# Prologue rescheduling: bias placement, first-batch residual work, and layer-3 product order and waits

A Trainium2 kernel in raw Bass, reviewed for correctness before it was run.

## The reference

~~~python
import numpy as np
import jax
import jax.numpy as jnp
def _softmax(x, axis=-1):
    return jax.nn.softmax(x, axis=axis)
def _gelu(x):
    return jax.nn.gelu(x, approximate=True)
def _silu(x):
    return jax.nn.silu(x)
def _sigmoid(x):
    return jax.nn.sigmoid(x)
def _layernorm(x, axis=-1, eps=1e-05):
    m = jnp.mean(x, axis=axis, keepdims=True)
    v = jnp.var(x, axis=axis, keepdims=True)
    return (x - m) / jnp.sqrt(v + eps)
def _scatter_add(tgt, idx, src, axis=0):
    return tgt.at[idx].add(src)
def _segment_sum(src, seg, n):
    return jax.ops.segment_sum(src, seg, n)
kernel_name = 'mk_cond_resid_d4_seqx_r8_a96619'
def setup_inputs(seed: int=0):
    np.random.seed(seed)
    _w = jnp.asarray
    def _rec_inputs():
        import jax
        import jax.numpy as jnp
        _rk = jax.random.key(seed)
        x = -0.000125 + 0.9999 * jax.random.normal(jax.random.fold_in(_rk, 1), (8, 128, 512), jnp.float32)
        _lenS = 128 - jax.random.randint(jax.random.fold_in(_rk, 7), (8,), 0, max(1, 128 // 4) + 1, jnp.int32)
        _lenS2 = 128 - jax.random.randint(jax.random.fold_in(_rk, 8), (8,), 0, max(1, 128 // 4) + 1, jnp.int32)
        itok_B_6_15 = jax.random.randint(jax.random.fold_in(_rk, 11), (8,), 6, 16, jnp.int32)
        itok_B_3_7 = jax.random.randint(jax.random.fold_in(_rk, 12), (8,), 3, 8, jnp.int32)
        itok_B_1_14 = jax.random.randint(jax.random.fold_in(_rk, 13), (8,), 1, 15, jnp.int32)
        condB_coeff = 0.00219231 + 0.0100837 * jax.random.normal(jax.random.fold_in(_rk, 14), (8,), jnp.float32)
        _validS = jnp.arange(128)[None, :] < _lenS[:, None]
        _validS2 = jnp.arange(128)[None, :] < _lenS2[:, None]
        _causal = jnp.tril(jnp.ones((128, 128), dtype=bool))
        mask_Bx4096x4096_ik1 = jnp.where(jnp.ones((8, 512, 512), dtype=bool), 1, 0).astype(jnp.int32)
        return (x, itok_B_6_15, itok_B_3_7, itok_B_1_14, condB_coeff, mask_Bx4096x4096_ik1)
    x, itok_B_6_15, itok_B_3_7, itok_B_1_14, condB_coeff, mask_Bx4096x4096_ik1 = _rec_inputs()
    def _L0_cond_setup():
        import jax, jax.numpy as jnp
        import numpy as np
        B, S, D_IN, D_OUT = (4, 256, 512, 512)
        RANK, MAX_LORAS = (16, 32)
        key = jax.random.key(seed)
        ks = jax.random.split(key, 6)
        x = jax.random.normal(ks[0], (B, S, D_IN), dtype=jnp.float32)
        adapter_ids = jax.random.randint(ks[1], (B,), 0, MAX_LORAS)
        base_weight = jax.random.normal(ks[2], (D_OUT, D_IN), dtype=jnp.float32) * D_IN ** (-0.5)
        base_bias = jax.random.normal(ks[3], (D_OUT,), dtype=jnp.float32) * 0.01
        lora_A_w = jax.random.normal(ks[4], (MAX_LORAS, RANK, D_IN), dtype=jnp.float32) * D_IN ** (-0.5)
        lora_B_w = jax.random.normal(ks[5], (MAX_LORAS, D_OUT, RANK), dtype=jnp.float32) * RANK ** (-0.5)
        return {'x': x, 'adapter_ids': adapter_ids, 'base_weight': base_weight, 'base_bias': base_bias, 'lora_A_w': lora_A_w, 'lora_B_w': lora_B_w}
    _L0_cond_all = _L0_cond_setup()
    _L0_cond_in = {k: v for k, v in _L0_cond_all.items() if k in ('base_weight', 'base_bias', 'lora_A_w', 'lora_B_w')}
    del _L0_cond_all
    def _L1_cond_setup():
        import jax, jax.numpy as jnp
        import numpy as np
        MAX_LORAS, OUT, IN = (8, 512, 512)
        B, S = (4, 256)
        key = jax.random.key(seed)
        k1, k2, k3 = jax.random.split(key, 3)
        x = jax.random.normal(k1, (B, S, IN), dtype=jnp.float32)
        weight = jax.random.normal(k2, (MAX_LORAS, OUT, IN), dtype=jnp.float32) * 0.02
        adapter_ids = jax.random.randint(k3, (B,), 0, MAX_LORAS, dtype=jnp.int32)
        return {'x': x, 'weight': weight, 'adapter_ids': adapter_ids}
    _L1_cond_all = _L1_cond_setup()
    _L1_cond_in = {k: v for k, v in _L1_cond_all.items() if k in ('weight',)}
    del _L1_cond_all
    def _L2_cond_setup():
        import jax, jax.numpy as jnp
        import numpy as np
        B, S, D_IN = (8, 256, 512)
        A, D_OUT = (16, 512)
        key = jax.random.key(seed)
        k1, k2, k3 = jax.random.split(key, 3)
        x = jax.random.normal(k1, (B, S, D_IN), dtype=jnp.float32)
        weight = jax.random.normal(k2, (A, D_OUT, D_IN), dtype=jnp.float32) * 0.02
        adapter_ids = jax.random.randint(k3, (B,), 0, A, dtype=jnp.int64)
        return {'x': x, 'weight': weight, 'adapter_ids': adapter_ids}
    _L2_cond_all = _L2_cond_setup()
    _L2_cond_in = {k: v for k, v in _L2_cond_all.items() if k in ('weight',)}
    del _L2_cond_all
    def _L3_cond_setup():
        import jax, jax.numpy as jnp
        import numpy as np
        B, S, D_IN, D_OUT = (4, 64, 512, 512)
        key = jax.random.key(seed)
        k1, k2, k3, k4, k5 = jax.random.split(key, 5)
        hidden_states = jax.random.normal(k1, (B, S, D_IN), dtype=jnp.float32)
        W = jax.random.normal(k2, (D_OUT, D_IN), dtype=jnp.float32) * 0.02
        b = jax.random.normal(k3, (D_OUT,), dtype=jnp.float32) * 0.02
        coeff = jax.random.normal(k4, (B,), dtype=jnp.float32) * 0.01
        mask = jax.random.randint(k5, (B, D_IN, D_OUT), 0, 2, dtype=jnp.int32)
        return {'hidden_states': hidden_states, 'W': W, 'b': b, 'coeff': coeff, 'mask': mask}
    _L3_cond_all = _L3_cond_setup()
    _L3_cond_in = {k: v for k, v in _L3_cond_all.items() if k in ('W', 'b')}
    del _L3_cond_all
    return {'x': x, 'itok_B_6_15': itok_B_6_15, 'itok_B_3_7': itok_B_3_7, 'itok_B_1_14': itok_B_1_14, 'condB_coeff': condB_coeff, 'mask_Bx4096x4096_ik1': mask_Bx4096x4096_ik1, 'L0_cond_base_weight': _L0_cond_in['base_weight'], 'L0_cond_base_bias': _L0_cond_in['base_bias'], 'L0_cond_lora_A_w': _L0_cond_in['lora_A_w'], 'L0_cond_lora_B_w': _L0_cond_in['lora_B_w'], 'L1_cond_weight': _L1_cond_in['weight'], 'L2_cond_weight': _L2_cond_in['weight'], 'L3_cond_W': _L3_cond_in['W'], 'L3_cond_b': _L3_cond_in['b']}
def reference(x, itok_B_6_15, itok_B_3_7, itok_B_1_14, condB_coeff, mask_Bx4096x4096_ik1, L0_cond_base_weight, L0_cond_base_bias, L0_cond_lora_A_w, L0_cond_lora_B_w, L1_cond_weight, L2_cond_weight, L3_cond_W, L3_cond_b):
    import jax
    import jax.numpy as jnp
    def _L0_cond_ref(x, adapter_ids, base_weight, base_bias, lora_A_w, lora_B_w):
        import jax, jax.numpy as jnp
        import numpy as np
        B, S, D_IN, D_OUT = (4, 256, 512, 512)
        RANK, MAX_LORAS = (16, 32)
        result = jnp.einsum('bsd,od->bso', x, base_weight) + base_bias
        A = lora_A_w[adapter_ids]
        Bw = lora_B_w[adapter_ids]
        h = jnp.einsum('bsd,brd->bsr', x, A)
        lora_out = jnp.einsum('bsr,bor->bso', h, Bw)
        result = result + lora_out
        return result.astype(x.dtype)
    def _L1_cond_ref(x, weight, adapter_ids):
        import jax, jax.numpy as jnp
        import numpy as np
        MAX_LORAS, OUT, IN = (8, 512, 512)
        B, S = (4, 256)
        w = weight[adapter_ids]
        return jnp.einsum('bsi,boi->bso', x, w)
    def _L2_cond_ref(x, weight, adapter_ids):
        import jax, jax.numpy as jnp
        import numpy as np
        B, S, D_IN = (8, 256, 512)
        A, D_OUT = (16, 512)
        w = weight[adapter_ids]
        return jnp.einsum('bij,bkj->bik', x, w)
    def _L3_cond_ref(hidden_states, W, b, coeff, mask):
        import jax, jax.numpy as jnp
        import numpy as np
        B, S, D_IN, D_OUT = (4, 64, 512, 512)
        output = jnp.einsum('bsi,oi->bso', hidden_states, W) + b
        sign = (2 * mask - 1).astype(hidden_states.dtype)
        diff = jnp.einsum('bsi,bio->bso', hidden_states, sign)
        return output + diff * coeff[:, None, None]
    x = x + _L0_cond_ref(x, itok_B_6_15, L0_cond_base_weight, L0_cond_base_bias, L0_cond_lora_A_w, L0_cond_lora_B_w)
    x = x + _L1_cond_ref(x, L1_cond_weight, itok_B_3_7)
    x = x + _L2_cond_ref(x, L2_cond_weight, itok_B_1_14)
    x = x + _L3_cond_ref(x, L3_cond_W, L3_cond_b, condB_coeff, mask_Bx4096x4096_ik1)
    return x
_drawn_inputs = setup_inputs
def setup_inputs(seed=0):
    import zlib
    import numpy as np
    out = dict(_drawn_inputs(seed))
    spreads = {}
    factors = {'L0_cond_base_bias': 8.0, 'L3_cond_b': 7.066}
    for name, (base, spread) in spreads.items():
        noise = np.random.default_rng([zlib.crc32(name.encode()), seed]).standard_normal(out[name].shape)
        drawn = base * np.exp(spread * noise) if base else spread * noise
        out[name] = jnp.asarray(drawn.astype(out[name].dtype))
    for name, factor in factors.items():
        out[name] = (out[name] * factor).astype(out[name].dtype)
    return out
~~~

## The kernel before

This version passed the check below.

~~~python
from contextlib import ExitStack
import concourse.bass as bass
from concourse import mybir
ALU = mybir.AluOpType
ACT = mybir.ActivationFunctionType
F32 = mybir.dt.float32
F32R = mybir.dt.float32r
I32 = mybir.dt.int32
P = 128
Q = 32
def adapter_chain(nc, x, ids_lora, ids_w1, ids_w2, coeff, mask, base_w, base_b, lora_a, lora_b, w1, w2, w3, b3, out):
    NB, S, D = x.shape
    C = D // P
    R = lora_a.shape[1]
    KB = D // Q
    assert S == P and D == P * C and 2 * R == Q and R * C <= P
    ctx = ExitStack()
    with ctx:
        def sb(name, shape, dt=F32):
            return ctx.enter_context(nc.sbuf_tensor(name, shape, dt))
        def ps(name, shape):
            return ctx.enter_context(nc.psum_tensor(name, shape, F32))
        def sem(name):
            return ctx.enter_context(nc.semaphore(name))
        ident = sb("ident", [P, P])
        ids = sb("ids", [1, 3 * NB], I32)
        coeff_all = sb("coeff_all", [P, NB])
        bias_rows = sb("bias_rows", [2, D])
        bias_hi = sb("bias_hi", [2, D], F32R)
        bias_lo = sb("bias_lo", [2, D], F32R)
        ones2 = sb("ones2", [2, P], F32R)
        bias3 = sb("bias3", [2, D], F32R)
        base_raw = sb("base_raw", [P, C, D])
        w3_raw = sb("w3_raw", [P, C, D])
        base_hi = sb("base_hi", [P, C, D], F32R)
        base_lo = sb("base_lo", [P, C, D], F32R)
        w3_hi = sb("w3_hi", [P, C, D], F32R)
        w3_lo = sb("w3_lo", [P, C, D], F32R)
        w1_raw = sb("w1_raw", [P, KB, P])
        w2_raw = sb("w2_raw", [P, KB, P])
        w1_t = sb("w1_t", [P, C, D])
        w2_t = sb("w2_t", [P, C, D])
        w1_hi = sb("w1_hi", [P, C, D], F32R)
        w1_lo = sb("w1_lo", [P, C, D], F32R)
        w2_hi = sb("w2_hi", [P, C, D], F32R)
        w2_lo = sb("w2_lo", [P, C, D], F32R)
        mask_raw = sb("mask_raw", [P, C * D], I32)
        sign = sb("sign", [P, C, D], F32R)
        a_raw = sb("a_raw", [R, D])
        lora_at = sb("lora_at", [P, C, 3, 2 * R], F32R)
        b_raw = sb("b_raw", [3 * Q, KB, R])
        b_t = sb("b_t", [3 * Q, D])
        h_stack = sb("h_stack", [P, S], F32R)
        b_stack = sb("b_stack", [P, D], F32R)
        x_n = [sb(f"x{l}_n", [P, D]) for l in range(4)]
        x_hi = [sb(f"x{l}_hi", [P, C, S], F32R) for l in range(4)]
        x_lo = [sb(f"x{l}_lo", [P, C, S], F32R) for l in range(4)]
        diff = sb("diff", [P, D])
        y_n = sb("y_n", [P, D])
        ps_31 = ps("ps_31", [P, D])
        ps_sign = ps("ps_sign", [P, D])
        ps_20 = ps("ps_20", [P, D])
        ps_xt = [ps(f"ps_xt{k}", [P, C, S]) for k in range(2)]
        ps_lora = ps("ps_lora", [P, 512])
        ps_wt = [ps(f"ps_wt{k}", [P, C, P]) for k in range(2)]
        ps_h = ps_lora[0:3 * 2 * R, 0:S]
        ps_at = ps_lora[:, S:S + C * R].rearrange("p (c r) -> p c r", c=C)
        ids_ld = [sem(f"ids{k}_ld") for k in range(3)]
        coeff_ld = sem("coeff_ld")
        bias_ld = sem("bias_ld")
        bias_put = [sem(f"bias_put{k}") for k in range(2)]
        base_ld = [sem(f"base_ld{k}") for k in range(C)]
        first_ld = [[sem(f"first{n}_ld{k}") for k in range(C)] for n in (1, 2, 3)]
        x_ld = sem("x_ld")
        x_spare_ld = sem("x_spare_ld")
        a_ld = sem("a_ld")
        b_ld = sem("b_ld")
        w1_ld = sem("w1_ld")
        w2_ld = sem("w2_ld")
        mask_ld = sem("mask_ld")
        y_st = sem("y_st")
        ident_zero = sem("ident_zero")
        ident_ok = sem("ident_ok")
        ones_ok = sem("ones_ok")
        bias_hi_ok = sem("bias_hi_ok")
        bias_lo_ok = sem("bias_lo_ok")
        base_diag_ok = sem("base_diag_ok")
        w3_diag_ok = sem("w3_diag_ok")
        unit_tp = sem("unit_tp")
        unit_hi = sem("unit_hi")
        unit_lo = sem("unit_lo")
        x_tp = [sem(f"x{l}_tp") for l in range(4)]
        x_hi_ok = [sem(f"x{l}_hi_ok") for l in range(4)]
        x_lo_ok = [sem(f"x{l}_lo_ok") for l in range(4)]
        x_ok = [None] + [sem(f"x{l}_ok") for l in range(1, 4)]
        mm = [sem(f"mm{l}") for l in range(4)]
        mm_sign = sem("mm_sign")
        a_tp = sem("a_tp")
        a_hi_ok = sem("a_hi_ok")
        a_lo_ok = sem("a_lo_ok")
        h_mm = sem("h_mm")
        h_hi_ok = sem("h_hi_ok")
        h_lo_ok = sem("h_lo_ok")
        b_tp = sem("b_tp")
        b_hi_ok = sem("b_hi_ok")
        b_lo_ok = sem("b_lo_ok")
        w1_tp = sem("w1_tp")
        w2_tp = sem("w2_tp")
        w1_hi_ok = sem("w1_hi_ok")
        w2_hi_ok = sem("w2_hi_ok")
        w1_lo_ok = sem("w1_lo_ok")
        w2_lo_ok = sem("w2_lo_ok")
        sign_ok = sem("sign_ok")
        diff_ok = sem("diff_ok")
        y_ok = sem("y_ok")
        LOOP = (4, NB)
        BASE, W1, W2, W3 = range(0, 4 * C, C)
        WARM_UP = 12
        def before(eng, s, n):
            if not isinstance(n, int) or n > 0:
                eng.wait_ge(s, n)
        def spare(l, b):
            return 3 - l if isinstance(b, int) and (l, b) in ((0, 1), (3, NB - 1)) else l
        halves = [(h * C // 2, (h + 1) * C // 2) for h in range(2)]
        def unit_bank(n):
            units = [ps_wt[0], ps_wt[1], ps_sign, ps_31]
            if n >= W2:
                units = [ps_wt[0], ps_wt[1], ps_sign] if n < W3 else [ps_wt[0], ps_sign]
            bank = units[n % C % len(units)]
            return bank[:] if bank in ps_wt else bank[:].rearrange("p (c o) -> p c o", c=C)
        def unit_after(n):
            return n - C + 1 if n < W2 else (max(W2, n - 2) if n < W3 else max(W3, n - 1))
        def layer0_bank(b):
            return ps_wt[1][:].rearrange("p c o -> p (c o)") if isinstance(b, int) and b == 2 else ps_20[:]
        def as_loaded(raw):
            return raw[:].rearrange("p k j -> p (k j)").rearrange("p (n i) -> p n i", i=D)
        block = ctx.enter_context(nc.Block())
        @block.sync
        def _(sp):
            def index(k, b, count):
                return sp.value_load(ids[0:1, bass.ds(b + k * NB, 1)], min_val=0, max_val=count - 1)
            def load_x(b):
                before(sp, x_tp[0], b)
                sp.dma_start(x_n[0][:], x[bass.ds(b, 1)].rearrange("a s d -> (a s) d")).then_inc(x_ld, 16)
            def load_lora(b):
                i = index(0, b, lora_a.shape[0])
                before(sp, a_tp, b)
                sp.dma_start(a_raw[:], lora_a[bass.ds(i, 1)].rearrange("a r d -> (a r) d")).then_inc(a_ld, 16)
                before(sp, b_tp, b)
                for q in range(3):
                    sp.dma_start(b_raw[q * Q:(q + 1) * Q],
                                 lora_b[bass.ds(i, 1)].rearrange("a (p k) r -> (a p) k r", k=KB)).then_inc(b_ld, 16)
            def load_rows(dst, src, k, s):
                sp.dma_start(dst[:, k, :], src[k * P:(k + 1) * P, :]).then_inc(s[k], 16)
            def load_first(dst, weights, n, units):
                i = index(n, 0, weights.shape[0])
                for k in units:
                    src = weights[bass.ds(i, 1), k * P:(k + 1) * P, :].rearrange("a p i -> (a p) i")
                    sp.dma_start(as_loaded(dst)[:, k, :], src).then_inc(first_ld[n - 1][k], 16)
            def load_adapter(dst, weights, k, b, tp, s):
                i = index(k, b, weights.shape[0])
                if isinstance(b, int) and b == 1:
                    sp.wait_ge(unit_tp, (W1, W2)[k - 1] + C)
                else:
                    sp.wait_ge(tp, (b - 1) * C)
                for q in range(P // Q):
                    src = weights[bass.ds(i, 1), :, q * P:(q + 1) * P]
                    sp.dma_start(dst[q * Q:(q + 1) * Q], src.rearrange("a (k r) i -> (a r) k i", r=Q)).then_inc(s, 16)
            def load_mask(b):
                before(sp, sign_ok, b)
                sp.dma_start(mask_raw[:], mask[bass.ds(b, 1)].rearrange("a (p c) o -> (a p) (c o)", c=C)).then_inc(mask_ld, 16)
            def store_y(b):
                sp.wait_ge(y_ok, b + 1)
                sp.dma_start(out[bass.ds(b, 1)].rearrange("a s d -> (a s) d"), y_n[:]).then_inc(y_st, 16)
            def put_bias(k, rows):
                sp.wait_ge(bias_lo_ok, 1)
                for n, part in enumerate((bias_hi, bias_lo)):
                    sp.dma_start(rows[n:n + 1].bitcast(F32), part[k:k + 1].bitcast(F32)).then_inc(bias_put[k], 16)
            def step(t):
                load_x(t)
                load_lora(t)
                load_adapter(w1_raw, w1, 1, t, w1_tp, w1_ld)
                load_adapter(w2_raw, w2, 2, t, w2_tp, w2_ld)
                store_y(t - 3)
                load_mask(t - 1)
            load_x(0)
            for k in range(C):
                load_rows(base_raw, base_w, k, base_ld)
            sp.wait_ge(ids_ld[0], 16)
            load_lora(0)
            sp.wait_ge(ids_ld[1], 16)
            load_first(w1_raw, w1, 1, range(0, 2))
            sp.dma_start(x_n[spare(0, 1)][:], x[1]).then_inc(x_spare_ld, 16)
            put_bias(0, b_stack[3 * Q:3 * Q + 2])
            load_first(w1_raw, w1, 1, range(2, C))
            load_lora(1)
            sp.wait_ge(ids_ld[2], 16)
            load_first(w2_raw, w2, 2, range(0, C // 2))
            load_x(2)
            load_first(w2_raw, w2, 2, range(C // 2, C))
            load_lora(2)
            load_adapter(w1_raw, w1, 1, 1, w1_tp, w1_ld)
            for k in range(C):
                load_rows(w3_raw, w3, k, first_ld[2])
            put_bias(1, bias3[:])
            load_adapter(w2_raw, w2, 2, 1, w2_tp, w2_ld)
            load_mask(0)
            load_adapter(w1_raw, w1, 1, 2, w1_tp, w1_ld)
            load_adapter(w2_raw, w2, 2, 2, w2_tp, w2_ld)
            load_mask(1)
            step(3)
            with sp.Fori(*LOOP) as t:
                step(t)
            store_y(NB - 3)
            load_mask(NB - 1)
            store_y(NB - 2)
            store_y(NB - 1)
            sp.wait_ge(y_st, 16 * NB)
        @block.gpsimd
        def _(pool):
            nc.gpsimd.memset(ident[:], 0.0).then_inc(ident_zero, 1)
            pool.wait_ge(ident_zero, 1)
            nc.gpsimd.affine_select(out=ident[:], in_=ident[:], compare_op=ALU.not_equal, fill=1.0, base=0,
                                    pattern=[[-1, P]], channel_multiplier=1).then_inc(ident_ok, 1)
            for k, v in enumerate((base_b, b3)):
                pool.dma_start(bias_rows[k:k + 1], v.rearrange("(a b) -> a b", a=1)).then_inc(bias_ld, 16)
            pool.wait_ge(ident_ok, 1)
            nc.gpsimd.memset(ones2[:].bitcast(F32), 1.0).then_inc(ones_ok, 1)
            pool.wait_ge(ones_ok, 1)
            nc.gpsimd.memset(h_stack[3 * Q:P].bitcast(F32), 1.0).then_inc(ones_ok, 1)
            pool.wait_ge(ones_ok, 2)
            pool.dma_start(coeff_all[:], coeff.rearrange("(a b) -> a b", a=1).broadcast_to([P, NB])).then_inc(coeff_ld, 16)
            def add_diag(raw, k, ok):
                v = raw[:, k, k * P:(k + 1) * P]
                nc.gpsimd.tensor_tensor(v, v, ident[:], ALU.add).then_inc(ok, 1)
                pool.wait_ge(ok, k + 1)
            def w1_rest(b, parts):
                for h in parts:
                    a, e = halves[h]
                    pool.wait_ge(w1_hi_ok, 2 * (b - 1) + h + 1)
                    nc.gpsimd.tensor_tensor(w1_lo[:, a:e], w1_t[:, a:e], w1_hi[:, a:e].bitcast(F32),
                                            ALU.subtract).then_inc(w1_lo_ok, 1)
            for k in range(C):
                pool.wait_ge(base_ld[k], 16)
                add_diag(base_raw, k, base_diag_ok)
            for k in range(C):
                pool.wait_ge(first_ld[2][k], 16)
                add_diag(w3_raw, k, w3_diag_ok)
            w1_rest(1, [0])
            w1_rest(2, [0, 1])
            w1_rest(3, [0, 1])
            with pool.Fori(*LOOP) as t:
                w1_rest(t, [0, 1])
        @block.scalar
        def _(act):
            for k, v in enumerate((ids_lora, ids_w1, ids_w2)):
                act.dma_start(ids[:, k * NB:(k + 1) * NB], v.rearrange("(a b) -> a b", a=1)).then_inc(ids_ld[k], 16)
            def units_round(dst, n, units=range(C)):
                for k in units:
                    act.wait_ge(unit_tp, n + k + 1)
                    nc.scalar.activation(dst[:, :, k * P:(k + 1) * P], unit_bank(n + k), ACT.Copy).then_inc(unit_hi, 1)
            def x_round(l, b):
                act.wait_ge(x_tp[l], b + 1)
                if spare(l, b) == l:
                    before(act, mm[l], b)
                nc.scalar.activation(x_hi[spare(l, b)][:], ps_xt[1 - l % 2][:], ACT.Copy).then_inc(x_hi_ok[l], 1)
            def w_round(dst, src, b, tp, used, ok):
                for h, (a, e) in enumerate(halves):
                    act.wait_ge(tp, C * (b - 1) + e)
                    if h == 0:
                        act.wait_ge(used, b)
                    nc.scalar.activation(dst[:, a:e], src[:, a:e], ACT.Copy).then_inc(ok, 1)
            def w1_round(b):
                w_round(w1_hi, w1_t, b, w1_tp, mm[1], w1_hi_ok)
            def w2_round(b):
                w_round(w2_hi, w2_t, b, w2_tp, mm[2], w2_hi_ok)
            def a_round(b):
                act.wait_ge(a_tp, b + 1)
                before(act, h_mm, b)
                nc.scalar.activation(lora_at[:, :, :, 0:R], ps_at.unsqueeze(2).broadcast_to([P, C, 3, R]),
                                     ACT.Copy).then_inc(a_hi_ok, 1)
            def b_round(b):
                act.wait_ge(b_tp, b + 1)
                before(act, mm[0], b)
                nc.scalar.activation(b_stack[0:3 * Q], b_t[:], ACT.Copy).then_inc(b_hi_ok, 1)
            def h_round(b):
                act.wait_ge(h_mm, b + 1)
                nc.scalar.activation(h_stack[0:3 * Q], ps_h, ACT.Copy).then_inc(h_hi_ok, 1)
            def x1_out(b):
                act.wait_ge(mm[0], b + 1)
                before(act, x_ok[2], b)
                nc.scalar.activation(x_n[1][:], layer0_bank(b), ACT.Copy).then_inc(x_ok[1], 1)
            def signs(b):
                act.wait_ge(mask_ld, 16 * (b + 1))
                before(act, mm_sign, b)
                nc.scalar.activation(sign[:].rearrange("p c o -> p (c o)"), mask_raw[:], ACT.Copy,
                                     scale=2.0, bias=-1.0).then_inc(sign_ok, 1)
            def scale_diff(b):
                act.wait_ge(mm_sign, b + 1)
                before(act, y_ok, b)
                nc.scalar.activation(diff[:], ps_sign[:], ACT.Copy,
                                     scale=coeff_all[:, bass.ds(b, 1)]).then_inc(diff_ok, 1)
            def step(t):
                x_round(1, t - 1)
                scale_diff(t - 3)
                signs(t - 2)
                x_round(0, t)
                a_round(t)
                w2_round(t - 1)
                x_round(3, t - 2)
                b_round(t)
                h_round(t)
                w1_round(t)
                x1_out(t)
                x_round(2, t - 1)
            x_round(0, 0)
            act.wait_ge(bias_ld, 2 * 16)
            nc.scalar.activation(bias_hi[:], bias_rows[:], ACT.Copy).then_inc(bias_hi_ok, 1)
            units_round(base_hi, BASE)
            a_round(0)
            b_round(0)
            h_round(0)
            x_round(0, 1)
            x1_out(0)
            units_round(w1_hi, W1)
            a_round(1)
            b_round(1)
            x_round(1, 0)
            h_round(1)
            units_round(w2_hi, W2, range(0, C // 2))
            x_round(0, 2)
            units_round(w2_hi, W2, range(C // 2, C - 1))
            a_round(2)
            units_round(w2_hi, W2, range(C - 1, C))
            b_round(2)
            x1_out(1)
            h_round(2)
            x_round(2, 0)
            x_round(1, 1)
            w1_round(1)
            signs(0)
            units_round(w3_hi, W3, range(0, 2))
            x_round(3, 0)
            units_round(w3_hi, W3, range(2, C))
            x1_out(2)
            w2_round(1)
            x_round(2, 1)
            w1_round(2)
            act.wait_ge(coeff_ld, 16)
            step(3)
            with act.Fori(*LOOP) as t:
                step(t)
            x_round(1, NB - 1)
            scale_diff(NB - 3)
            signs(NB - 2)
            w2_round(NB - 1)
            x_round(3, NB - 2)
            x_round(2, NB - 1)
            scale_diff(NB - 2)
            signs(NB - 1)
            x_round(3, NB - 1)
            scale_diff(NB - 1)
        @block.vector
        def _(dve):
            def units_rest(lo, hi, n, units=range(C)):
                for k in units:
                    dve.wait_ge(unit_hi, n + k + 1)
                    nc.vector.tensor_tensor(lo[:, :, k * P:(k + 1) * P], unit_bank(n + k),
                                            hi[:, :, k * P:(k + 1) * P].bitcast(F32), ALU.subtract).then_inc(unit_lo, 1)
            def x_rest(l, b):
                dve.wait_ge(x_hi_ok[l], b + 1)
                nc.vector.tensor_tensor(x_lo[spare(l, b)][:], ps_xt[1 - l % 2][:], x_hi[spare(l, b)][:].bitcast(F32),
                                        ALU.subtract).then_inc(x_lo_ok[l], 1)
            def w_turn(dst, raw, b, ld, used, tp, chunks=range(C)):
                dve.wait_ge(ld, 16 * (P // Q) * b)
                before(dve, used, 2 * (b - 1))
                for c in chunks:
                    nc.vector.transpose(dst[:, c, :].rearrange("p (k j) -> p k j", j=Q),
                                        raw[:].rearrange("p k (j c) -> p c k j", c=C)[:, c]).then_inc(tp, 1)
            def w1_turn(b, chunks=range(C)):
                w_turn(w1_t, w1_raw, b, w1_ld, w1_lo_ok, w1_tp, chunks)
            def w2_turn(b):
                w_turn(w2_t, w2_raw, b, w2_ld, w2_lo_ok, w2_tp)
            def w_rest(lo, t_, hi, b, hi_ok, lo_ok, parts):
                for h in parts:
                    a, e = halves[h]
                    dve.wait_ge(hi_ok, 2 * (b - 1) + h + 1)
                    nc.vector.tensor_tensor(lo[:, a:e], t_[:, a:e], hi[:, a:e].bitcast(F32), ALU.subtract).then_inc(lo_ok, 1)
            def w2_rest(b):
                w_rest(w2_lo, w2_t, w2_hi, b, w2_hi_ok, w2_lo_ok, [0, 1])
            def a_rest(b):
                dve.wait_ge(a_hi_ok, b + 1)
                nc.vector.tensor_tensor(lora_at[:, :, :, R:2 * R], ps_at.unsqueeze(2).broadcast_to([P, C, 3, R]),
                                        lora_at[:, :, :, 0:R].bitcast(F32), ALU.subtract).then_inc(a_lo_ok, 1)
            def b_turn(b):
                dve.wait_ge(b_ld, 3 * 16 * (b + 1))
                before(dve, b_lo_ok, b)
                nc.vector.transpose(b_t[:].rearrange("q (p k) -> q k p", k=KB),
                                    b_raw[:].unsqueeze(2).broadcast_to([3 * Q, KB, 2, R])).then_inc(b_tp, 1)
            def b_rest(b):
                dve.wait_ge(b_hi_ok, b + 1)
                nc.vector.tensor_tensor(b_stack[2 * Q:3 * Q], b_t[2 * Q:3 * Q], b_stack[2 * Q:3 * Q].bitcast(F32),
                                        ALU.subtract).then_inc(b_lo_ok, 1)
            def h_rest(b):
                dve.wait_ge(h_hi_ok, b + 1)
                nc.vector.tensor_tensor(h_stack[Q:2 * Q], ps_h[Q:2 * Q], h_stack[Q:2 * Q].bitcast(F32),
                                        ALU.subtract).then_inc(h_lo_ok, 1)
            def x2_out(b):
                before(dve, x_ok[3], b)
                dve.wait_ge(mm[1], b + 1)
                nc.vector.tensor_tensor(x_n[2][:], ps_31[:], x_n[1][:], ALU.add).then_inc(x_ok[2], 1)
            def x3_out(b):
                dve.wait_ge(mm[2], b + 1)
                nc.vector.tensor_tensor(x_n[3][:], ps_20[:], x_n[2][:], ALU.add).then_inc(x_ok[3], 1)
            def y_out(b):
                dve.wait_ge(diff_ok, b + 1)
                dve.wait_ge(mm[3], b + 1)
                before(dve, y_st, 16 * b)
                nc.vector.tensor_tensor(y_n[:], ps_31[:], diff[:], ALU.add).then_inc(y_ok, 1)
            def step(t):
                w2_turn(t - 1)
                x_rest(1, t - 1)
                b_turn(t)
                y_out(t - 3)
                x3_out(t - 2)
                x_rest(0, t)
                a_rest(t)
                w1_turn(t)
                x2_out(t - 1)
                x_rest(3, t - 2)
                b_rest(t)
                h_rest(t)
                w2_rest(t - 1)
                x_rest(2, t - 1)
            x_rest(0, 0)
            units_rest(base_lo, base_hi, BASE)
            dve.wait_ge(bias_hi_ok, 1)
            nc.vector.tensor_tensor(bias_lo[:], bias_rows[:], bias_hi[:].bitcast(F32), ALU.subtract).then_inc(bias_lo_ok, 1)
            a_rest(0)
            b_turn(0)
            b_rest(0)
            h_rest(0)
            x_rest(0, 1)
            units_rest(w1_lo, w1_hi, W1, range(0, C // 2))
            b_turn(1)
            a_rest(1)
            units_rest(w1_lo, w1_hi, W1, range(C // 2, C))
            b_rest(1)
            x_rest(1, 0)
            h_rest(1)
            units_rest(w2_lo, w2_hi, W2, range(0, C // 2))
            x_rest(0, 2)
            units_rest(w2_lo, w2_hi, W2, range(C // 2, C - 1))
            b_turn(2)
            a_rest(2)
            units_rest(w2_lo, w2_hi, W2, range(C - 1, C))
            x2_out(0)
            b_rest(2)
            w1_turn(1, range(0, C // 2))
            h_rest(2)
            x_rest(2, 0)
            w1_turn(1, range(C // 2, C))
            x_rest(1, 1)
            w_rest(w1_lo, w1_t, w1_hi, 1, w1_hi_ok, w1_lo_ok, [1])
            x3_out(0)
            w2_turn(1)
            units_rest(w3_lo, w3_hi, W3, range(0, 2))
            x_rest(3, 0)
            x2_out(1)
            units_rest(w3_lo, w3_hi, W3, range(2, C))
            w2_rest(1)
            x_rest(2, 1)
            w1_turn(2)
            step(3)
            with dve.Fori(*LOOP) as t:
                step(t)
            w2_turn(NB - 1)
            x_rest(1, NB - 1)
            y_out(NB - 3)
            x3_out(NB - 2)
            x_rest(3, NB - 2)
            x2_out(NB - 1)
            w2_rest(NB - 1)
            x_rest(2, NB - 1)
            x3_out(NB - 1)
            y_out(NB - 2)
            x_rest(3, NB - 1)
            y_out(NB - 1)
        @block.tensor
        def _(pe):
            def units_turn(raw, n, ready, units=range(C)):
                for k in units:
                    pe.wait_ge(*ready(k))
                    before(pe, unit_lo, unit_after(n + k))
                    bank = unit_bank(n + k)
                    for c in range(C):
                        last = nc.tensor.transpose(bank[:, c, :], raw[:, k, c:D:C], ident[:])
                    last.then_inc(unit_tp, 1)
            def x_turn(l, b):
                if l > 0:
                    pe.wait_ge(x_ok[l], b + 1)
                elif not isinstance(b, int) or b > 1:
                    pe.wait_ge(x_ld, 16 * b)
                else:
                    pe.wait_ge((x_ld, x_spare_ld)[b], 16)
                rows = spare(0, b) if l == 0 else l
                if l == 0 and isinstance(b, int) and b == 1:
                    pe.wait_ge(x_lo_ok[0], 1)
                for c in range(C):
                    last = nc.tensor.transpose(ps_xt[1 - l % 2][:, c, :], x_n[rows][:, c:D:C], ident[:])
                last.then_inc(x_tp[l], 1)
            def a_turn(b):
                if isinstance(b, int):
                    pe.wait_ge(a_ld, 16 * (b + 1))
                for c in range(C):
                    last = nc.tensor.transpose(ps_at[:, c, :], a_raw[:, c:D:C], ident[0:R, 0:R])
                last.then_inc(a_tp, 1)
            def products(dst, x, hi, lo, chunks=range(C), closes=True):
                for c in chunks:
                    nc.tensor.matmul(dst, x_hi[x][:, c], hi[:, c], start=(c == 0), stop=False)
                    nc.tensor.matmul(dst, x_hi[x][:, c], lo[:, c], start=False, stop=False)
                    last = nc.tensor.matmul(dst, x_lo[x][:, c], hi[:, c], start=False, stop=(closes and c == C - 1))
                return last
            def first_layer0():
                pe.wait_ge(unit_hi, BASE + C)
                pe.wait_ge(x_lo_ok[0], 1)
                for c in range(C):
                    nc.tensor.matmul(ps_20[:], x_hi[0][:, c], base_hi[:, c], start=(c == 0), stop=False)
                    nc.tensor.matmul(ps_20[:], x_lo[0][:, c], base_hi[:, c], start=False, stop=False)
                h_products(0)
                x_turn(0, 1)
                pe.wait_ge(unit_lo, BASE + C)
                for c in range(C):
                    nc.tensor.matmul(ps_20[:], x_hi[0][:, c], base_lo[:, c], start=False, stop=False)
                pe.wait_ge(bias_put[0], 2 * 16)
                lora_bias(0)
            def h_products(b):
                pe.wait_ge(a_lo_ok, b + 1)
                for c in range(C):
                    a = lora_at[:, c].rearrange("p n r -> p (n r)")
                    nc.tensor.matmul(ps_h, a, x_hi[spare(0, b)][:, c], start=(c == 0), stop=False)
                    last = nc.tensor.matmul(ps_h, a, x_lo[spare(0, b)][:, c], start=False, stop=(c == C - 1))
                last.then_inc(h_mm, 1)
            def layer0(b, between=None):
                pe.wait_ge(x_lo_ok[0], b + 1)
                products(layer0_bank(b), spare(0, b), base_hi, base_lo, range(0, C // 2), closes=False)
                h_products(b)
                if between:
                    between()
                products(layer0_bank(b), spare(0, b), base_hi, base_lo, range(C // 2, C), closes=False)
                lora_bias(b)
            def lora_bias(b):
                pe.wait_ge(h_lo_ok, b + 1)
                pe.wait_ge(b_lo_ok, b + 1)
                nc.tensor.matmul(layer0_bank(b), h_stack[0:3 * Q + 2], b_stack[0:3 * Q + 2],
                                 start=False, stop=True).then_inc(mm[0], 1)
            def layer1(b, between=None):
                pe.wait_ge(x_lo_ok[1], b + 1)
                if isinstance(b, int) and b == 0:
                    pe.wait_ge(unit_lo, W1 + C)
                else:
                    pe.wait_ge(w1_lo_ok, 2 * b)
                before(pe, y_ok, b - 1)
                products(ps_31[:], 1, w1_hi, w1_lo, range(0, C // 2))
                if between:
                    between()
                products(ps_31[:], 1, w1_hi, w1_lo, range(C // 2, C)).then_inc(mm[1], 1)
            def layer2(b):
                pe.wait_ge(x_lo_ok[2], b + 1)
                if isinstance(b, int) and b == 0:
                    pe.wait_ge(unit_lo, W2 + C)
                else:
                    pe.wait_ge(w2_lo_ok, 2 * b)
                products(ps_20[:], 2, w2_hi, w2_lo).then_inc(mm[2], 1)
            def layer3_signs(b):
                pe.wait_ge(x_lo_ok[3], b + 1)
                pe.wait_ge(sign_ok, b + 1)
                before(pe, diff_ok, b)
                for c in range(C):
                    nc.tensor.matmul(ps_sign[:], x_hi[spare(3, b)][:, c], sign[:, c], start=(c == 0), stop=False)
                    last = nc.tensor.matmul(ps_sign[:], x_lo[spare(3, b)][:, c], sign[:, c], start=False, stop=(c == C - 1))
                last.then_inc(mm_sign, 1)
            def layer3(b, chunks=range(C)):
                last = products(ps_31[:], spare(3, b), w3_hi, w3_lo, chunks, closes=False)
                if C - 1 in chunks:
                    nc.tensor.matmul(ps_31[:], ones2[:], bias3[:], start=False, stop=True).then_inc(mm[3], 1)
            def step(t):
                layer3_signs(t - 3)
                layer3(t - 3)
                x_turn(1, t - 1)
                layer2(t - 2)
                pe.wait_ge(a_ld, 16 * (t + 1))
                x_turn(0, t)
                a_turn(t)
                layer1(t - 1, lambda: x_turn(3, t - 2))
                layer0(t)
                x_turn(2, t - 1)
            pe.wait_ge(ident_ok, 1)
            for k in range(WARM_UP):
                nc.tensor.transpose(ps_31[:, 0:P], ident[:], ident[:])
            x_turn(0, 0)
            units_turn(base_raw, BASE, lambda k: (base_diag_ok, k + 1))
            a_turn(0)
            pe.wait_ge(ones_ok, 2)
            first_layer0()
            units_turn(as_loaded(w1_raw), W1, lambda k: (first_ld[0][k], 16))
            a_turn(1)
            x_turn(1, 0)
            layer0(1)
            units_turn(as_loaded(w2_raw), W2, lambda k: (first_ld[1][k], 16), range(0, C // 2))
            x_turn(0, 2)
            units_turn(as_loaded(w2_raw), W2, lambda k: (first_ld[1][k], 16), range(C // 2, C - 1))
            layer1(0)
            a_turn(2)
            units_turn(as_loaded(w2_raw), W2, lambda k: (first_ld[1][k], 16), range(C - 1, C))
            layer0(2, lambda: x_turn(2, 0))
            x_turn(1, 1)
            layer2(0)
            units_turn(w3_raw, W3, lambda k: (w3_diag_ok, k + 1), range(0, 2))
            layer1(1, lambda: x_turn(3, 0))
            units_turn(w3_raw, W3, lambda k: (w3_diag_ok, k + 1), range(2, C))
            x_turn(2, 1)
            pe.wait_ge(unit_lo, W3 + C)
            pe.wait_ge(bias_put[1], 2 * 16)
            step(3)
            with pe.Fori(*LOOP) as t:
                step(t)
            layer3_signs(NB - 3)
            layer3(NB - 3)
            x_turn(1, NB - 1)
            layer2(NB - 2)
            layer1(NB - 1, lambda: x_turn(3, NB - 2))
            layer3_signs(NB - 2)
            x_turn(2, NB - 1)
            layer3(NB - 2, range(C // 2))
            layer2(NB - 1)
            layer3(NB - 2, range(C // 2, C - 1))
            x_turn(3, NB - 1)
            layer3(NB - 2, range(C - 1, C))
            layer3_signs(NB - 1)
            layer3(NB - 1)
_INS = ['x', 'itok_B_6_15', 'itok_B_3_7', 'itok_B_1_14', 'condB_coeff', 'mask_Bx4096x4096_ik1',
        'L0_cond_base_weight', 'L0_cond_base_bias', 'L0_cond_lora_A_w', 'L0_cond_lora_B_w',
        'L1_cond_weight', 'L2_cond_weight', 'L3_cond_W', 'L3_cond_b']
def kernel(**inputs):
    import numpy as _np
    import concourse.bacc as _bacc
    from concourse import mybir as _mybir
    from concourse.bass_utils import run_bass_kernel_spmd as _run
    nc = _bacc.Bacc("TRN2", target_bir_lowering=False, num_devices=1)
    arrays, args = {}, []
    for name in _INS:
        a = _np.ascontiguousarray(inputs[name])
        arrays[f"in_{name}_dram"] = a
        args.append(nc.dram_tensor(f"in_{name}_dram", a.shape, _mybir.dt.from_np(a.dtype), kind="ExternalInput").ap())
    shape = inputs['x'].shape
    args.append(nc.dram_tensor("out_0_dram", shape, _mybir.dt.from_np(_np.dtype('float32')), kind="ExternalOutput").ap())
    adapter_chain(nc, *args)
    r = _run(nc, [arrays], core_ids=[0])
    return r.results[0]["out_0_dram"]
~~~

## The change

The change shortens the prologue of the adapter chain. The layer-0 bias copy moves to the ScalarE queue, and the spare x load and the first w1 loads of units 2 and 3 are issued earlier. GpSimd takes over the batch-1 low-part subtraction for w2, and several ScalarE and VectorE steps are reordered. `products` gains a `lo_ready` hook, so that layer 0 and layer 3 of the first batch can run every product that needs only the high parts while the low parts are still being made. The wait for the w3 low parts therefore moves from before `step(3)` into `layer3`.

~~~diff
--- before.py
+++ after.py
@@ -133,8 +133,12 @@
         def layer0_bank(b):
             return ps_wt[1][:].rearrange("p c o -> p (c o)") if isinstance(b, int) and b == 2 else ps_20[:]
         def as_loaded(raw):
             return raw[:].rearrange("p k j -> p (k j)").rearrange("p (n i) -> p n i", i=D)
+        def put_bias(eng, k, rows):
+            eng.wait_ge(bias_lo_ok, 1)
+            for n, part in enumerate((bias_hi, bias_lo)):
+                eng.dma_start(rows[n:n + 1].bitcast(F32), part[k:k + 1].bitcast(F32)).then_inc(bias_put[k], 16)
         block = ctx.enter_context(nc.Block())
         @block.sync
         def _(sp):
             def index(k, b, count):
@@ -171,12 +175,8 @@
                 sp.dma_start(mask_raw[:], mask[bass.ds(b, 1)].rearrange("a (p c) o -> (a p) (c o)", c=C)).then_inc(mask_ld, 16)
             def store_y(b):
                 sp.wait_ge(y_ok, b + 1)
                 sp.dma_start(out[bass.ds(b, 1)].rearrange("a s d -> (a s) d"), y_n[:]).then_inc(y_st, 16)
-            def put_bias(k, rows):
-                sp.wait_ge(bias_lo_ok, 1)
-                for n, part in enumerate((bias_hi, bias_lo)):
-                    sp.dma_start(rows[n:n + 1].bitcast(F32), part[k:k + 1].bitcast(F32)).then_inc(bias_put[k], 16)
             def step(t):
                 load_x(t)
                 load_lora(t)
                 load_adapter(w1_raw, w1, 1, t, w1_tp, w1_ld)
@@ -187,13 +187,11 @@
             for k in range(C):
                 load_rows(base_raw, base_w, k, base_ld)
             sp.wait_ge(ids_ld[0], 16)
             load_lora(0)
+            sp.dma_start(x_n[spare(0, 1)][:], x[1]).then_inc(x_spare_ld, 16)
             sp.wait_ge(ids_ld[1], 16)
-            load_first(w1_raw, w1, 1, range(0, 2))
-            sp.dma_start(x_n[spare(0, 1)][:], x[1]).then_inc(x_spare_ld, 16)
-            put_bias(0, b_stack[3 * Q:3 * Q + 2])
-            load_first(w1_raw, w1, 1, range(2, C))
+            load_first(w1_raw, w1, 1, range(C))
             load_lora(1)
             sp.wait_ge(ids_ld[2], 16)
             load_first(w2_raw, w2, 2, range(0, C // 2))
             load_x(2)
@@ -201,9 +199,9 @@
             load_lora(2)
             load_adapter(w1_raw, w1, 1, 1, w1_tp, w1_ld)
             for k in range(C):
                 load_rows(w3_raw, w3, k, first_ld[2])
-            put_bias(1, bias3[:])
+            put_bias(sp, 1, bias3[:])
             load_adapter(w2_raw, w2, 2, 1, w2_tp, w2_ld)
             load_mask(0)
             load_adapter(w1_raw, w1, 1, 2, w1_tp, w1_ld)
             load_adapter(w2_raw, w2, 2, 2, w2_tp, w2_ld)
@@ -233,21 +231,29 @@
             def add_diag(raw, k, ok):
                 v = raw[:, k, k * P:(k + 1) * P]
                 nc.gpsimd.tensor_tensor(v, v, ident[:], ALU.add).then_inc(ok, 1)
                 pool.wait_ge(ok, k + 1)
-            def w1_rest(b, parts):
+            def w_rest(lo, t_, hi, b, hi_ok, lo_ok, parts):
                 for h in parts:
                     a, e = halves[h]
-                    pool.wait_ge(w1_hi_ok, 2 * (b - 1) + h + 1)
-                    nc.gpsimd.tensor_tensor(w1_lo[:, a:e], w1_t[:, a:e], w1_hi[:, a:e].bitcast(F32),
-                                            ALU.subtract).then_inc(w1_lo_ok, 1)
+                    pool.wait_ge(hi_ok, 2 * (b - 1) + h + 1)
+                    nc.gpsimd.tensor_tensor(lo[:, a:e], t_[:, a:e], hi[:, a:e].bitcast(F32), ALU.subtract).then_inc(lo_ok, 1)
+            def w1_rest(b, parts):
+                w_rest(w1_lo, w1_t, w1_hi, b, w1_hi_ok, w1_lo_ok, parts)
+            def w2_rest(b):
+                pool.wait_ge(w1_lo_ok, 1)
+                w_rest(w2_lo, w2_t, w2_hi, b, w2_hi_ok, w2_lo_ok, [0])
+                pool.wait_ge(w2_lo_ok, 1)
+                w_rest(w2_lo, w2_t, w2_hi, b, w2_hi_ok, w2_lo_ok, [1])
+                pool.wait_ge(w2_lo_ok, 2)
             for k in range(C):
                 pool.wait_ge(base_ld[k], 16)
                 add_diag(base_raw, k, base_diag_ok)
             for k in range(C):
                 pool.wait_ge(first_ld[2][k], 16)
                 add_diag(w3_raw, k, w3_diag_ok)
             w1_rest(1, [0])
+            w2_rest(1)
             w1_rest(2, [0, 1])
             w1_rest(3, [0, 1])
             with pool.Fori(*LOOP) as t:
                 w1_rest(t, [0, 1])
@@ -316,17 +322,18 @@
             x_round(0, 0)
             act.wait_ge(bias_ld, 2 * 16)
             nc.scalar.activation(bias_hi[:], bias_rows[:], ACT.Copy).then_inc(bias_hi_ok, 1)
             units_round(base_hi, BASE)
+            put_bias(act, 0, b_stack[3 * Q:3 * Q + 2])
             a_round(0)
             b_round(0)
             h_round(0)
             x_round(0, 1)
             x1_out(0)
             units_round(w1_hi, W1)
             a_round(1)
+            x_round(1, 0)
             b_round(1)
-            x_round(1, 0)
             h_round(1)
             units_round(w2_hi, W2, range(0, C // 2))
             x_round(0, 2)
             units_round(w2_hi, W2, range(C // 2, C - 1))
@@ -337,14 +344,14 @@
             h_round(2)
             x_round(2, 0)
             x_round(1, 1)
             w1_round(1)
+            units_round(w3_hi, W3, range(0, C // 2))
             signs(0)
-            units_round(w3_hi, W3, range(0, 2))
             x_round(3, 0)
-            units_round(w3_hi, W3, range(2, C))
+            w2_round(1)
+            units_round(w3_hi, W3, range(C // 2, C))
             x1_out(2)
-            w2_round(1)
             x_round(2, 1)
             w1_round(2)
             act.wait_ge(coeff_ld, 16)
             step(3)
@@ -432,22 +439,22 @@
                 h_rest(t)
                 w2_rest(t - 1)
                 x_rest(2, t - 1)
             x_rest(0, 0)
-            units_rest(base_lo, base_hi, BASE)
             dve.wait_ge(bias_hi_ok, 1)
             nc.vector.tensor_tensor(bias_lo[:], bias_rows[:], bias_hi[:].bitcast(F32), ALU.subtract).then_inc(bias_lo_ok, 1)
+            units_rest(base_lo, base_hi, BASE)
             a_rest(0)
             b_turn(0)
             b_rest(0)
             h_rest(0)
             x_rest(0, 1)
-            units_rest(w1_lo, w1_hi, W1, range(0, C // 2))
+            units_rest(w1_lo, w1_hi, W1, range(0, C - 1))
+            a_rest(1)
+            units_rest(w1_lo, w1_hi, W1, range(C - 1, C))
             b_turn(1)
-            a_rest(1)
-            units_rest(w1_lo, w1_hi, W1, range(C // 2, C))
+            x_rest(1, 0)
             b_rest(1)
-            x_rest(1, 0)
             h_rest(1)
             units_rest(w2_lo, w2_hi, W2, range(0, C // 2))
             x_rest(0, 2)
             units_rest(w2_lo, w2_hi, W2, range(C // 2, C - 1))
@@ -462,14 +469,13 @@
             w1_turn(1, range(C // 2, C))
             x_rest(1, 1)
             w_rest(w1_lo, w1_t, w1_hi, 1, w1_hi_ok, w1_lo_ok, [1])
             x3_out(0)
+            units_rest(w3_lo, w3_hi, W3, range(0, C // 2))
             w2_turn(1)
-            units_rest(w3_lo, w3_hi, W3, range(0, 2))
             x_rest(3, 0)
             x2_out(1)
-            units_rest(w3_lo, w3_hi, W3, range(2, C))
-            w2_rest(1)
+            units_rest(w3_lo, w3_hi, W3, range(C // 2, C))
             x_rest(2, 1)
             w1_turn(2)
             step(3)
             with dve.Fori(*LOOP) as t:
@@ -514,25 +520,27 @@
                     pe.wait_ge(a_ld, 16 * (b + 1))
                 for c in range(C):
                     last = nc.tensor.transpose(ps_at[:, c, :], a_raw[:, c:D:C], ident[0:R, 0:R])
                 last.then_inc(a_tp, 1)
-            def products(dst, x, hi, lo, chunks=range(C), closes=True):
+            def products(dst, x, hi, lo, chunks=range(C), closes=True, lo_ready=None):
                 for c in chunks:
-                    nc.tensor.matmul(dst, x_hi[x][:, c], hi[:, c], start=(c == 0), stop=False)
-                    nc.tensor.matmul(dst, x_hi[x][:, c], lo[:, c], start=False, stop=False)
+                    last = nc.tensor.matmul(dst, x_hi[x][:, c], hi[:, c], start=(c == 0), stop=False)
+                    if not lo_ready:
+                        nc.tensor.matmul(dst, x_hi[x][:, c], lo[:, c], start=False, stop=False)
                     last = nc.tensor.matmul(dst, x_lo[x][:, c], hi[:, c], start=False, stop=(closes and c == C - 1))
+                if lo_ready:
+                    lo_ready()
+                    for c in chunks:
+                        nc.tensor.matmul(dst, x_hi[x][:, c], lo[:, c], start=False, stop=False)
                 return last
             def first_layer0():
                 pe.wait_ge(unit_hi, BASE + C)
                 pe.wait_ge(x_lo_ok[0], 1)
-                for c in range(C):
-                    nc.tensor.matmul(ps_20[:], x_hi[0][:, c], base_hi[:, c], start=(c == 0), stop=False)
-                    nc.tensor.matmul(ps_20[:], x_lo[0][:, c], base_hi[:, c], start=False, stop=False)
-                h_products(0)
-                x_turn(0, 1)
-                pe.wait_ge(unit_lo, BASE + C)
-                for c in range(C):
-                    nc.tensor.matmul(ps_20[:], x_hi[0][:, c], base_lo[:, c], start=False, stop=False)
+                def lo_ready():
+                    h_products(0)
+                    x_turn(0, 1)
+                    pe.wait_ge(unit_lo, BASE + C)
+                products(ps_20[:], 0, base_hi, base_lo, closes=False, lo_ready=lo_ready)
                 pe.wait_ge(bias_put[0], 2 * 16)
                 lora_bias(0)
             def h_products(b):
                 pe.wait_ge(a_lo_ok, b + 1)
@@ -580,9 +588,13 @@
                     nc.tensor.matmul(ps_sign[:], x_hi[spare(3, b)][:, c], sign[:, c], start=(c == 0), stop=False)
                     last = nc.tensor.matmul(ps_sign[:], x_lo[spare(3, b)][:, c], sign[:, c], start=False, stop=(c == C - 1))
                 last.then_inc(mm_sign, 1)
             def layer3(b, chunks=range(C)):
-                last = products(ps_31[:], spare(3, b), w3_hi, w3_lo, chunks, closes=False)
+                first = isinstance(b, int) and b == 0
+                if first:
+                    pe.wait_ge(unit_hi, W3 + C)
+                products(ps_31[:], spare(3, b), w3_hi, w3_lo, chunks, closes=False,
+                         lo_ready=(lambda: pe.wait_ge(unit_lo, W3 + C)) if first else None)
                 if C - 1 in chunks:
                     nc.tensor.matmul(ps_31[:], ones2[:], bias3[:], start=False, stop=True).then_inc(mm[3], 1)
             def step(t):
                 layer3_signs(t - 3)
@@ -619,9 +631,8 @@
             units_turn(w3_raw, W3, lambda k: (w3_diag_ok, k + 1), range(0, 2))
             layer1(1, lambda: x_turn(3, 0))
             units_turn(w3_raw, W3, lambda k: (w3_diag_ok, k + 1), range(2, C))
             x_turn(2, 1)
-            pe.wait_ge(unit_lo, W3 + C)
             pe.wait_ge(bias_put[1], 2 * 16)
             step(3)
             with pe.Fori(*LOOP) as t:
                 step(t)
~~~

## The check

The check is the build for the chip, then a run in the instruction-level simulator with its race detector on. The run must end, and the outputs must be finite and agree with the reference within bounds. The ways it can end:

A. it passes
B. a data race: two accesses to the same memory (SBUF, PSUM or DRAM) that nothing orders, a PSUM bank conflict among them
C. a semaphore race: a wait that different increments can meet, or an increment or clear that is not ordered with a wait and can change what the wait sees
D. deadlock or hang: instructions wait on each other for ever, whether the build finds the cycle, the simulator stops, or the run times out
E. NaN or inf turns up in an output or on the way
F. wrong values: finite, but they differ from the reference by more than the check allows
G. a read of memory that was never written or still holds another tile's data, or an access out of bounds
H. the build refuses the kernel: no space, an operand or instruction that the hardware rules do not allow, or a check of the builder such as low-precision accumulation
I. the chip stops the program with an error

## The review, before the run

**Least trusted place: `ps_sign` at the start of `step(3)` on TensorE.** The old prologue ran `pe.wait_ge(unit_lo, W3 + C)` before `step(3)`. It guarded w3_lo, and it also freed the unit banks. The new waits sit inside `layer3(0)`, but `step` calls `layer3_signs(t - 3)` first.

- With C=4 and W3=12, `unit_bank(n)` picks from `[ps_wt[0], ps_sign]` by n % 4 % 2. Units 12 to 15 land on ps_wt0, ps_sign, ps_wt0, ps_sign.
- Unit 15 is read from `ps_sign` by ScalarE (`units_round`) and then by VectorE (`units_rest`).
- `layer3_signs(0)` opens a group on `ps_sign[:]` with `start=(c == 0)`. It waits for x_lo_ok[3] ≥ 1 and sign_ok ≥ 1; `before(pe, diff_ok, 0)` emits nothing.

Neither wait covers unit 15:

- ScalarE runs `signs(0)`, `x_round(3, 0)`, `w2_round(1)`, and only then w3 units 2 and 3. So sign_ok=1 precedes unit_hi=16.
- VectorE runs `x_rest(3, 0)`, `x2_out(1)`, and then w3 units 2 and 3. So x_lo_ok[3]=1 precedes unit_lo=16, and so does x_ok[2]=2, the wait in `x_turn(2, 1)`.
- The last unit wait on TensorE is `unit_after(15)` = 14, which covers units up to 13.
- bias_put[1] comes from SP and says nothing about unit_lo.

The sign matmuls can therefore overwrite `ps_sign` while ScalarE or VectorE still has unit 15 to read. That is an unordered write against reads, in one PSUM bank. The Trainium skill's PSUM page says TensorE writing a bank and quadrant that another engine reads is a collision which the hardware does not arbitrate. The two rounding activations of `w2_round(1)` now stand ahead of those unit reads and widen the window.

**Second doubt: `pool.wait_ge(w1_lo_ok, 1)` in the new `w2_rest`.** For b=1 this semaphore gets one increment from GpSimd (half 0) and one from VectorE (half 1), unordered with each other. Either can satisfy ≥ 1. No data depends on the wait, since w2 work is guarded by w2_hi_ok, but a strict semaphore check could object, and this point comes earlier in the run. The older waits at 2·b need both increments and are unambiguous.

**Checked and found safe**
- `put_bias(act, 0, ...)`: bias_lo_ok follows bias_hi_ok on VectorE, and both increments precede their waiters. The DMAs write b_stack rows 96 and 97, apart from `b_round`'s rows 0–95. TensorE waits for 32.
- Early spare x load: x_n[3] has no earlier user, and `x3_out(0)` comes after `x_turn(0, 1)`.
- `a_rest(1)` between w1 units 2 and 3: `units_round(w1_hi, W1)` and `a_turn(1)` need only base unit_lo, so there is no cycle. Unit 7 in ps_31 is covered by `layer1(0)` waiting for unit_lo 8.
- `x_round(1, 0)` before `b_round(1)`: VectorE has the matching order, and x_tp[1] does not depend on b_tp=2.
- Pool w2 residual: w2_hi_ok implies the w2_tp values and mm[2] ≥ 1, so w2_t is ready and w2_lo is no longer read. `layer2(1)` and `w2_turn(2)` both wait for w2_lo_ok 2.
- Delaying Pool's `w1_rest(2, ...)` makes no cycle. w2_hi_ok comes from `w2_round(1)`, ahead of `w1_round(2)` on ScalarE.
- ps_31 for `layer3(0)`: `x_turn(2, 1)` waits for x_ok[2]=2, so `x2_out(1)` has read it. w3 units do not use this bank.
- ps_20, ps_xt, ps_lora and ps_wt1 keep their earlier guards.
- `products` with `lo_ready` issues the same terms, with start only at c=0. The returned `last` is not the final matmul there, but neither caller uses it. `layer3(0)` still closes with the bias matmul.
- Loop trips use symbolic b, so `first` is false and their instructions are unchanged.
- Shapes, dtypes and allocation are unchanged.

Without a race detector, the same hole could corrupt w3 unit 3, giving wrong values.

Chances: A 4%, B 67%, C 20%, D 3%, E 1%, F 3%, G 1%, H 1%, I 0%.

Forecast: B.

## The result

The version failed with a semaphore race.

~~~text
SemaphoreRace: Pool (I-581) waits for semaphore $174 w1_lo_ok >= 1, which can be met by Pool (I-579) (incremented it to 1) and also by DVE (I-939) (incremented it to 2): on hardware the wait may pass after either.
~~~

## Why

**The fault.** The new `w2_rest` on GpSimd begins with `pool.wait_ge(w1_lo_ok, 1)`. For batch 1 that semaphore has two sources on two engines.

- GpSimd runs `w1_rest(1, [0])` just before `w2_rest(1)`; its subtract adds one on completion.
- VectorE runs `w_rest(w1_lo, w1_t, w1_hi, 1, w1_hi_ok, w1_lo_ok, [1])`, which also adds one.

The final count is 2, and nothing fixes which increment makes the 1. GpSimd's half waits for w1_hi_ok ≥ 1 and VectorE's half for w1_hi_ok ≥ 2. ScalarE raises those in `w1_round(1)` as 1 and then 2.

Once ScalarE has made both increments, the two subtracts are independent. VectorE has no wait on GpSimd's subtract.

GpSimd can be the later one. Before `w1_rest(1, [0])` it must finish four `add_diag(w3_raw, k, w3_diag_ok)` steps, each behind a w3 load. VectorE's half needs none of those, because the w3 units come later in the code of TensorE, ScalarE and VectorE.

In the failing run GpSimd's increment (I-579) made the value 1 and VectorE's (I-939) made it 2. The order could be reversed. If VectorE comes first, the wait I-581 can pass while GpSimd's own subtract is still unfinished. That is what the message states: the wait "can be met by" either increment.

**Why the earlier version did not trip.** The same two increments were already there: GpSimd had `w1_rest(1, [0])` and VectorE had the half `[1]`. Every wait on w1_lo_ok asked for both: `pe.wait_ge(w1_lo_ok, 2 * b)` in `layer1`, and `before(dve, used, 2 * (b - 1))` in `w_turn`, which `w1_turn` calls with w1_lo_ok as `used`; it is 2 for b=2. A wait for 2 means that both halves are done, in whichever order. Only the new wait asks for a partial count.

**Repair.** None is shown. The smallest is to delete `pool.wait_ge(w1_lo_ok, 1)` (not run). That restores the set of w1_lo_ok waits of the version that passed.

By the code, deletion should remove this report, and no data needs the wait:

- The following subtracts read w2_t and w2_hi and write w2_lo, while I-579 works on w1 tensors.
- The next GpSimd write to w1_lo, `w1_rest(2, [0, 1])`, waits for w1_hi_ok ≥ 3. That comes from `w1_round(2)`, which waits for mm[1] ≥ 2. That in turn comes from `layer1(1)`, which waits for w1_lo_ok ≥ 2.

Asking for 2 instead of 1 should also work (not run). It makes no cycle, since `w2_turn(1)` follows VectorE's half in code order, and w2_hi_ok depends on it. A separate semaphore for GpSimd's half, with the waits that count both halves changed to match, is a third way (not run).

The other two GpSimd waits in `w2_rest`, on w2_lo_ok for 1 and 2, are of another kind. For batch 1 only GpSimd increments that semaphore, and VectorE's next increments need `layer2(1)`, which waits for 2.

The moved bias copy, the load order, the reordered ScalarE and VectorE steps and the `lo_ready` hook play no part in this message.

**Not settled.** The reported race concerns a point in the prologue, ahead of `step(3)`. The run therefore neither confirms nor refutes the `ps_sign` suspicion. By the code, removing `pe.wait_ge(unit_lo, W3 + C)` ahead of `step(3)` leaves `layer3_signs(0)` writing `ps_sign` with no wait for the reads of unit 15 in that bank. Deleting the w1_lo_ok wait would not touch this, so the repaired kernel may still fail. Waiting for unit_lo ≥ 16 before `layer3_signs(0)` would close it (not run).

## On a chip

By the code this fault alone would do no harm: an early pass lets GpSimd go on to w2 work that has its own wait on w2_hi_ok, its next write to w1_lo waits for w1_hi_ok ≥ 3, and `layer1(1)`, which reads batch 1's w1_lo, waits for the count of both halves. Only the checker objects to this wait; the separate `ps_sign` question is not covered by that statement and no run shows it.

## The review in hindsight

The review named the cause and chose another letter. Its second doubt has the wait, both incrementing engines and the sentence "Either can satisfy ≥ 1", which is in substance the tool's message.

The step that went wrong is the weighing: "No data depends on the wait, since w2 work is guarded by w2_hi_ok, but a strict semaphore check could object". The lack of a data dependence was allowed to count against a report. A wait that different increments can meet is a fault in itself under this check, whatever the data does.

The review also wrote "this point comes earlier in the run", and the run ended with one report. On TensorE `layer1(1)` waits for both subtracts and stands ahead of w3 units 14 and 15, so both increments that can meet the ambiguous wait come before the `ps_sign` overlap can happen. Those two remarks together point to C, yet C got 20% and B 67%.

The `ps_sign` argument follows from the code, but the run does not test it. The review rightly called the two increments "unordered with each other" but did not show how VectorE could be first. The four w3 `add_diag` steps ahead of GpSimd's half show it.

## What to carry to other kernels

When work moves to another engine and a wait is added on an existing semaphore, list every engine whose increments could bring that semaphore to the awaited value. If two unordered engines contribute, a wait for a partial count can be ambiguous, and the checker can reject it even where no data depends on it. Consider waiting for the full count, a semaphore of one engine's own, or leaving out a wait that guards nothing, and check the choice for cycles and against the other waits on that semaphore. When two faults are suspected, place both in order, by each engine's program order and the waits between engines, before naming which is reported first.
